# A change to a kernel

A Trainium2 kernel in raw Bass. Each change is traced through the code before it is run; then its result is given, and at the end why.

## The inputs

From the reference program:

~~~python
kernel_name = 'mk_conv_seq_d1_conv_nchw16_5d5294'
~~~

The reference program's inputs, by name, type and shape:

~~~text
x: float32 [16, 16, 197, 768]
L0_conv_down_w: float32 [192, 768]
L0_conv_down_b: float32 [192]
L0_conv_ldw_w: float32 [192, 1, 3, 3]
L0_conv_lpw_w: float32 [192, 192]
L0_conv_lnorm_g: float32 [192]
L0_conv_lnorm_b: float32 [192]
L0_conv_tdw_w: float32 [192, 1, 3]
L0_conv_tpw_w: float32 [192, 192]
L0_conv_tmlp_w1: float32 [384, 192]
L0_conv_tmlp_b1: float32 [384]
L0_conv_tmlp_w2: float32 [192, 384]
L0_conv_tmlp_b2: float32 [192]
L0_conv_tnorm_g: float32 [192]
L0_conv_tnorm_b: float32 [192]
L0_conv_attn_in_w: float32 [576, 192]
L0_conv_attn_in_b: float32 [576]
L0_conv_attn_out_w: float32 [192, 192]
L0_conv_attn_out_b: float32 [192]
L0_conv_aproj_w: float32 [192, 192]
L0_conv_aproj_b: float32 [192]
L0_conv_anorm_g: float32 [192]
L0_conv_anorm_b: float32 [192]
L0_conv_gate_w1: float32 [192, 384]
L0_conv_gate_b1: float32 [192]
L0_conv_gate_w2: float32 [576, 192]
L0_conv_gate_b2: float32 [576]
L0_conv_up_w: float32 [768, 192]
L0_conv_up_b: float32 [768]
L0_conv_cls_w: float32 [768, 192]
L0_conv_cls_b: float32 [768]
~~~

## The kernel

This version passes the check below. Parts that the changes do not touch are left out, as marked.

~~~python
from contextlib import ExitStack
import concourse.bass as bass
from concourse import mybir
F32 = mybir.dt.float32
U32 = mybir.dt.uint32
ACT = mybir.ActivationFunctionType
ALU = mybir.AluOpType
AX = mybir.AxisListType
B, T, SIDE, C, A = 16, 16, 14, 768, 192
HW = SIDE * SIDE
PT = 2 * HW
HA = A // 2
KC = C // 128
PAIRS = T // 2
NPAIR = B * PAIRS
HID = 2 * A
KH = HID // 128
TOPK, HEADS = 8, 4
DH = A // HEADS
NANC = T * TOPK
EPS = 1e-5
PITCH = SIDE + 1
FP = PITCH * PITCH
GUARD = PITCH + 1
# ... lines 25 to 49 left out
def after(engine, clip, step):
    steps = CHAIN[engine]
    return clip * len(steps) + (steps.index(step) + 1)
def build(nc, xp, xcls, wdown, w96, wsetup, wcls, w2, aout, v96, v48, v128, consts, out, outcls):
    ds = bass.ds
    with ExitStack() as ctx:
        def sb(name, shape, dt=F32):
            return ctx.enter_context(nc.sbuf_tensor(name, shape, dt))
        def sem(name):
            return ctx.enter_context(nc.semaphore(name))
        WD = sb("WD", [128, KC, A])
# ... lines 61 to 65 left out
        VH = sb("VH", [DH, 3, HEADS])
        VP = sb("VP", [128, KH + 2 * KC])
        CST = sb("CST", [128, 2, 128])
        ONES = sb("ONES", [HA, 128])
        EPSC = sb("EPSC", [HA, 1])
# ... lines 71 to 74 left out
        def vec(name):
            a, m = V96[name]
            return VA[:, a:a + m]
        LPW, UP, AIN = wt("lpw", A), wt("up", C), wt("attn_in", 3 * A)
        APR, GW1, GW2 = wt("aproj", A), wt("gate1", A), wt("gate2", 3 * A)
        LDW = vec("ldw").rearrange("p (h k) -> p h k", k=9)
        TDW = vec("tdw").rearrange("p (h k) -> p h k", k=3)
        IDENT, MASK = CST[:, 0, :], CST[:, 1, :]
        XA = sb("XA", [128, KC, PT])
        XC = sb("XC", [128, KC, PT])
        PH = sb("PH", [HA, 2, GUARD + 4 * FP + 2])
        DL = sb("DL", [HA, 2, T + 2, HW])
        NRM = sb("NRM", [HA, 4, PAIRS, PT])
        CV = sb("CV", [HA, 2, 2 * FP])
        TV = sb("TV", [HA, 2, PT])
# ... lines 90 to 95 stand in the diff
        RY = sb("RY", [HA, 2, PT])
        RT = sb("RT", [HA, 2, PT])
        FT = sb("FT", [HA, 2, PT])
        FU = sb("FU", [HA, 2, 2, PT])
        FS = sb("FS", [HA, 2, B * T])
        MX = sb("MX", [1, 2, TOPK])
# ... lines 102 to 108 stand in the diff
        VV = sb("VV", [NANC, A])
        S = sb("S", [NANC, HEADS, NANC])
        ST = sb("ST", [NANC, HEADS, NANC])
        SM = sb("SM", [NANC, 3, HEADS])
        OH = sb("OH", [DH, HEADS, NANC])
        A1 = sb("A1", [HA, 2, NANC])
        A2 = sb("A2", [HA, 2, NANC])
        XCN = sb("XCN", [HA, 2, NANC])
        ASQ = sb("ASQ", [HA, 2, NANC])
        AY = sb("AY", [HA, NANC])
        AT = sb("AT", [HA, NANC])
        Z = sb("Z", [HA, 2, NANC])
        GIN = sb("GIN", [HA, 4])
        GH = sb("GH", [HA, 2])
        GT = sb("GT", [HA, 6])
        GM = sb("GM", [HA, 2])
        GG = sb("GG", [HA, 6])
        GB = sb("GB", [HA, 6])
        GC = sb("GC", [HA, 2])
        PS = ctx.enter_context(nc.psum_tensor("PS", [128, 8, 512], F32))
# ... lines 129 to 134 left out
        xa_loaded = [sem(f"xa_loaded{h}") for h in range(2)]
        xc_loaded = [sem(f"xc_loaded{h}") for h in range(2)]
        stored = [sem(f"stored{h}") for h in range(2)]
# ... lines 138 to 143 stand in the diff
        topk_step = sem("topk_step")
        gathered = sem("gathered")
        conv_taps = sem("conv_taps")
        conv_gelu = sem("conv_gelu")
        tconv_taps = sem("tconv_taps")
        tconv_gelu = sem("tconv_gelu")
# ... lines 150 to 160 left out
        newton_a = sem("newton_a")
# ... lines 162 to 164 left out
        weighted = sem("weighted")
        fused = sem("fused")
        scattered = sem("scattered")
        up_done = sem("up_done")
        resid = sem("resid")
        chain_pe = sem("chain_pe")
        chain_act = sem("chain_act")
        chain_dve = sem("chain_dve")
# ... lines 173 to 183 left out
        def halves(bank, n=PT, p=HA):
            return PS[0:p, bank:bank + 2, 0:n]
        def ph_base(slot):
            return GUARD + slot * (2 * FP)
# ... lines 188 to 190 left out
        def frame2(tile, start):
            v = tile[:, :, ds(start, FP)]
            return v.rearrange("p h (r c) -> p h r c", c=PITCH)[:, :, 0:SIDE, 0:SIDE]
        def rows(tile, half, start):
            v = tile[:, half, ds(start, SPAN)]
            return v.rearrange("p (r c) -> p r c", c=PITCH)[:, :, 0:SIDE]
# ... lines 197 to 237 left out
        def _(pe):
            setup = XC[0:HA].rearrange("p k n -> p (k n)")
            TPW = setup[:, 0:2 * A].rearrange("p (h c) -> p h c", h=2)
# ... lines 241 to 243 left out
            for m in range(2):
                for h in range(2):
                    mm = nc.tensor.matmul(PS[0:HA, m, 0:HID], TPW[:, h, HA * m:HA * m + HA], W1T[:, h, :],
                                          start=(h == 0), stop=(h == 1))
                mm.then_inc(setup_pe, 1)
            b2 = vec("mlp_b2")
            for h in range(2):
                mm = nc.tensor.matmul(PS[0:HA, 2, 0:1], ONES[:, 0:HA], b2[:, h:h + 1], start=(h == 0), stop=(h == 1))
            mm.then_inc(setup_pe, 1)
            pe.sem_inc(xa_used, 2)
            for done in (w1_done, w2_done, stats_done):
# ... lines 255 to 263 stand in the diff
                        mm = nc.tensor.matmul(PS[0:HA, m, 0:PT], WD[:, k, HA * m:HA * m + HA], XA[:, k, :],
# ... lines 265 to 270 stand in the diff
                for m in range(2):
                    for h in range(2):
                        mm = nc.tensor.matmul(PS[0:HA, 2 + m, 0:PT], LPW[:, h, HA * m:HA * m + HA], GL[:, h, :],
                                              start=(h == 0), stop=(h == 1))
                mm.then_inc(lpw_done, 1)
            def salience(s):
# ... lines 277 to 288 stand in the diff
                    mm.then_inc(w1_done, 1)
            def transition(s):
                pe.wait_ge(local_out, s + 1)
                for k in range(KH):
                    pe.wait_ge(h_ready, KH * s + (KH + k + 1))
                    for m in range(2):
# ... lines 295 to 355 stand in the diff
                for m in range(2):
                    for q in range(4):
# ... lines 358 to 403 stand in the diff
            pe.wait_ge(cls_mean, 1)
            WC = XC[0:HA].rearrange("p k n -> p (k n)")[:, 0:2 * C].rearrange("p (h n) -> p h n", h=2)
            for m in range(KC):
                pe.wait_ge(resid, KC * NPAIR + 2)
                if m >= 2:
                    pe.wait_ge(cls_out, m - 1)
                for h in range(2):
                    mm = nc.tensor.matmul(PS[:, 4 + m % 2, 0:B * T], WC[:, h, 128 * m:128 * m + 128], FS[:, h, :],
                                          start=(h == 0), stop=(h == 1))
                mm.then_inc(cls_mm, 1)
        @block.scalar
        def _(act):
# ... lines 416 to 421 left out
            def take_ph(s, j):
                act.wait_ge(xa_used, 2 * s + 4)
                act.wait_ge(gathered, s)
                hold(act, delta_ready, 2 * s)
                for h in range(2):
                    nc.scalar.activation(window(PH, h, ph_base(j & 1)),
                                         PS[0:HA, h, 0:PT].rearrange("p (f r c) -> p f r c", f=2, c=SIDE),
                                         ACT.Identity, bias=vec("down_b")[:, h:h + 1]).then_inc(ph_ready, 1)
            def take_abs(s, b, j):
                act.wait_ge(delta_ready, 2 * s + 2)
                hold(act, abs_summed, s)
                for h in range(2):
                    nc.scalar.activation(AD[:, h, :], DL[:, h, ds(2 * j + 1, 2), :].rearrange("p f n -> p (f n)"), ACT.Abs,
                                         accum_out=DPS[:, h, b & 1, ds(j, 1)]).then_inc(abs_ready, 1)
            def take_local(s, j):
                act.wait_ge(lpw_done, s + 1)
                hold(act, fused, s + 1)
                nc.scalar.activation(NRM[:, 0:2, j, :], halves(2), ACT.Identity).then_inc(local_out, 1)
                act.wait_ge(local_out, s + 1)
                hold(act, sq_summed, 2 * s + 1)
                nc.scalar.activation(SQ[:], NRM[:, 0:2, j, :], ACT.Square).then_inc(sq_ready, 1)
            def gelus(s):
                act.wait_ge(tconv_taps, 6 * s + 6)
                nc.scalar.activation(TV[:], TV[:], ACT.Gelu).then_inc(tconv_gelu, 1)
                act.wait_ge(w2_done, s + 1)
                for m in range(KH):
                    act.wait_ge(w1_done, KH * s + (m + 2))
                    nc.scalar.activation(H1[:, m, :], PS[:, (0, 1, 6)[m], 0:PT], ACT.Gelu,
                                         bias=VP[:, m:m + 1]).then_inc(h_ready, 1)
            def take_transition(s, j):
                hold(act, w2_done, s + 2)
                for h in range(2):
                    nc.scalar.activation(NRM[:, 2 + h, j, :], PS[0:HA, 2 + h, 0:PT], ACT.Identity,
                                         bias=vec("mlp_b2")[:, h:h + 1]).then_inc(trans_out, 1)
# ... lines 456 to 458 left out
            def conv_gelus(s):
                act.wait_ge(conv_taps, 18 * s + 18)
                act.wait_ge(lpw_done, s)
                for h in range(2):
                    nc.scalar.activation(GL[:, h, :].rearrange("p (f r c) -> p f r c", f=2, c=SIDE),
                                         window(CV, h, 0), ACT.Gelu).then_inc(conv_gelu, 1)
            def rsqrts(s):
                act.wait_ge(stats_done, s + 2)
                act.wait_ge(normed, s + 1)
# ... lines 468 to 519 stand in the diff
            pool.memset(DL[:, :, 0, :], 0.0).then_inc(consts_set, 1)
            pool.memset(DL[:, :, T + 1, :], 0.0).then_inc(consts_set, 1)
            for done in (gathered, sq_summed, scattered):
                pool.sem_inc(done, 1)
            pool.wait_ge(consts_set, 4)
            def sum_abs(s):
                pool.wait_ge(abs_ready, 2 * s + 2)
                pool.wait_ge(sal_ready, s)
                nc.gpsimd.tensor_tensor(ADS[:], AD[:, 0, :], AD[:, 1, :], ALU.add).then_inc(abs_summed, 1)
            def sum_squares(s, n):
# ... lines 530 to 554 stand in the diff
            sum_abs(0)
            gather(0, 0, 0)
            with pool.Fori(1, PAIRS) as j:
# ... lines 558 to 561 left out
            with pool.Fori(1, B) as b:
# ... lines 563 to 580 left out
        def _(dve):
# ... lines 582 to 597 left out
            for h in range(2):
                v.tensor_scalar(LPW[:, h, :], LPW[:, h, :], WM[0:HA, h:h + 1], None, ALU.subtract)
            for k in range(KH):
                v.tensor_scalar(W2[:, k, :], W2[:, k, :], WM[:, 2 + k:3 + k], None, ALU.subtract).then_inc(setup_dve, 1)
            dve.wait_ge(setup_pe, 3)
            v.tensor_tensor(vec("mlp_b2"), vec("mlp_b2"), PS[0:HA, 2, 0:1].to_broadcast([HA, 2]), ALU.subtract).then_inc(setup_dve, 1)
            def delta(s, b, j):
                dve.wait_ge(ph_ready, 2 * s + 2)
                here = ph_base(j & 1)
                before = here if isinstance(j, int) and j == 0 else ph_base(1 - (j & 1)) + FP
# ... lines 608 to 613 stand in the diff
                for k in range(3):
                    for h in range(2):
                        src = DL[:, h, ds(2 * j + k, 2), :].rearrange("p f n -> p (f n)")
                        if k == 0:
                            tap = v.tensor_scalar(TV[:, h, :], src, TDW[:, h, 0:1], None, ALU.mult)
                        else:
                            dve.wait_ge(tconv_taps, 6 * s + (2 * k + h - 1))
# ... lines 621 to 636 stand in the diff
            def frame_sums(k):
                dve.wait_ge(scattered, k + 2)
                v.tensor_reduce(FS[:, :, ds(2 * k, 2)], FU[:, k & 1, :, :].rearrange("p h (f n) -> p h f n", f=2), AX.X, ALU.add)
            def residual(k, m):
                dve.wait_ge(up_done, KC * k + (m + 1 + 2 * KC))
                if m % HK == 0:
                    dve.wait_ge(xc_loaded[m // HK], 16 * k + 16)
                v.scalar_tensor_tensor(out=XC[:, m, :], in0=PS[:, 4 + m % 2, 0:PT], scalar=VP[:, KH + m:KH + m + 1],
                                       in1=XC[:, m, :], op0=ALU.add, op1=ALU.add).then_inc(resid, 1)
            def topk(s):
                hold(dve, sal_ready, s + 1)
                for f in range(2):
                    sal = PS[0:1, 7, f * HW:(f + 1) * HW]
                    v.max(MX[:, f, :], sal).then_inc(topk_step, 1)
                for f in range(2):
                    sal = PS[0:1, 7, f * HW:(f + 1) * HW]
                    hold(dve, topk_step, 5 * s + 2)
                    v.max_index(IDN[:, f * TOPK:(f + 1) * TOPK], MX[:, f, :], sal).then_inc(topk_step, 1)
                dve.wait_ge(topk_step, 5 * s + 4)
# ... lines 656 to 661 stand in the diff
                for h in range(2):
                    dve.wait_ge(weighted, 2 * k + (h + 1))
                    last = v.scalar_tensor_tensor(out=FU[:, k & 1, h, :], in0=NRM[:, h, j, :], scalar=GG[:, h:h + 1],
                                                  in1=FT[:, h, :], op0=ALU.mult, op1=ALU.add)
                last.then_inc(fused, 1)
            def finalize(s, j):
                dve.wait_ge(rs_square, s + 1)
                v.scalar_tensor_tensor(out=RT[:], in0=halves(6), scalar=EPSC[:], in1=RT[:],
                                       op0=ALU.add, op1=ALU.mult).then_inc(newton_a, 1)
                dve.wait_ge(newton_a, s + 2)
                v.tensor_scalar(RT[:], RT[:], -0.5, 1.5, ALU.mult, ALU.add).then_inc(newton_b, 1)
                dve.wait_ge(newton_b, s + 1)
                v.tensor_tensor(RY[:], RY[:], RT[:], ALU.mult).then_inc(newton_c, 1)
                dve.wait_ge(newton_c, s + 1)
                for n in range(2):
# ... lines 677 to 793 stand in the diff
            for m in range(KC):
                dve.wait_ge(cls_mm, m + 1)
                v.scalar_tensor_tensor(out=XK[:, m, :], in0=PS[:, 4 + m % 2, 0:B * T],
                                       scalar=VP[:, KH + KC + m:KH + KC + m + 1], in1=XK[:, m, :],
                                       op0=ALU.add, op1=ALU.add).then_inc(cls_out, 1)
# ... lines 799 to 842 left out
~~~

## The check

Each version is built for the chip and then run in the instruction-level simulator with its race detector on. The run must end, and the outputs must be finite and agree with the reference within bounds. A version can fail by a data race, a semaphore race, a deadlock, NaN or inf, wrong values, a read of memory that it has not written, or a refusal by the build. The simulator fills memory that was never written with NaN and refuses most reads of bytes that still belong to an earlier tile.

## Change 1, to the kernel above

~~~diff
--- before.py
+++ after.py
@@ -90,6 +90,7 @@
         GL = sb("GL", [HA, 2, PT])
         H1 = sb("H1", [128, KH, PT])
         AD = sb("AD", [HA, 2, PT])
+        PD = sb("PD", [HA, 2, 2, PT])
         ADS = sb("ADS", [HA, PT])
         SQ = sb("SQ", [HA, 2, PT])
         SQS = sb("SQS", [HA, 2, PT])
@@ -102,7 +103,7 @@
         IDN = sb("IDN", [1, 2 * TOPK], U32)
         IDX = sb("IDX", [1, 2 * PAIRS, 2 * TOPK], U32)
         DPS = sb("DPS", [HA, 2, 2, PAIRS])
-        G = sb("G", [HA, 2, 4, NANC])
+        G = sb("G", [HA, 2, 2, NANC])
         TOK = sb("TOK", [HA, 2, NANC])
         QH = sb("QH", [DH, HEADS, NANC])
         KHD = sb("KHD", [DH, HEADS, NANC])
@@ -138,6 +139,7 @@
         xa_used = sem("xa_used")
         ph_ready = sem("ph_ready")
         delta_ready = sem("delta_ready")
+        ph_delta = sem("ph_delta")
         abs_ready = sem("abs_ready")
         abs_summed = sem("abs_summed")
         sal_ready = sem("sal_ready")
@@ -255,9 +257,10 @@
                 pe.sem_inc(done, 1)
             pe.wait_ge(setup_act, 1)
             pe.wait_ge(setup_dve, 7)
-            def down(s):
+            def down_start(s):
                 pe.wait_ge(h_ready, KH * s)
-                for k in range(KC):
+            def down_blocks(s, blocks):
+                for k in blocks:
                     if k % HK == 0:
                         pe.wait_ge(xa_loaded[k // HK], 16 * s + 16)
                     for m in range(2):
@@ -265,6 +268,9 @@
                                               start=(k == 0), stop=(k == KC - 1))
                     if k % HK == HK - 1:
                         mm.then_inc(xa_used, 1)
+            def down(s):
+                down_start(s)
+                down_blocks(s, range(KC))
             def local(s):
                 pe.wait_ge(conv_gelu, 2 * s + 2)
                 pe.wait_ge(trans_out, 2 * s + 1)
@@ -277,12 +283,13 @@
                 pe.wait_ge(abs_summed, s + 1)
                 pe.wait_ge(newton_a, s)
                 nc.tensor.matmul(PS[0:1, 7, 0:PT], ONES[:, 0:1], ADS[:], start=True, stop=True).then_inc(sal_ready, 1)
-            def hidden(s, with_a):
-                pe.wait_ge(tconv_gelu, s + 1)
-                if with_a:
-                    pe.wait_ge(ph_ready, 2 * s + 4)
-                pe.wait_ge(newton_a, s + 1)
-                for m in range(KH):
+            def hidden(s, blocks=range(KH), with_a=True):
+                if blocks[0] == 0:
+                    pe.wait_ge(tconv_gelu, s + 1)
+                    if with_a:
+                        pe.wait_ge(ph_ready, 2 * s + 4)
+                    pe.wait_ge(newton_a, s + 1)
+                for m in blocks:
                     for h in range(2):
                         mm = nc.tensor.matmul(PS[:, (0, 1, 6)[m], 0:PT], W1P[:, h, 128 * m:128 * m + 128], TV[:, h, :],
                                               start=(h == 0), stop=(h == 1))
@@ -295,61 +302,72 @@
                         mm = nc.tensor.matmul(PS[0:HA, 2 + m, 0:PT], W2[:, k, HA * m:HA * m + HA], H1[:, k, :],
                                               start=(k == 0), stop=(k == KH - 1))
                 mm.then_inc(w2_done, 1)
-            def stats(s, with_a):
+            def stats(s, with_a=True):
                 for n in range(2):
                     pe.wait_ge(sq_summed, 2 * s + (n + 2))
                     if n and with_a:
                         pe.wait_ge(topk_step, 5 * s + 10)
                     mm = nc.tensor.matmul(PS[0:HA, 6 + n, 0:PT], ONES[:, 0:HA], SQS[:, n, :], start=True, stop=True)
                 mm.then_inc(stats_done, 1)
-            def up(k):
+            def up_block(k, m):
+                pe.wait_ge(resid, KC * k + (m + 1))
+                for h in range(2):
+                    mm = nc.tensor.matmul(PS[:, 4 + m % 2, 0:PT], UP[:, h, 128 * m:128 * m + 128],
+                                          FU[:, k & 1, h, :], start=(h == 0), stop=(h == 1))
+                mm.then_inc(up_done, 1)
+            def up(k, s=None):
                 pe.wait_ge(scattered, k + 2)
                 for m in range(KC):
-                    pe.wait_ge(resid, KC * k + (m + 1))
-                    for h in range(2):
-                        mm = nc.tensor.matmul(PS[:, 4 + m % 2, 0:PT], UP[:, h, 128 * m:128 * m + 128],
-                                              FU[:, k & 1, h, :], start=(h == 0), stop=(h == 1))
-                    mm.then_inc(up_done, 1)
-            def chain(c):
+                    up_block(k, m)
+                    if s is not None and m == 1:
+                        salience(s)
+            def heads(c):
                 pe.wait_ge(resid, KC * PAIRS * c + 2)
                 pe.wait_ge(chain_dve, after("dve", c, "tok"))
                 for part in range(2):
                     for hd in range(HEADS):
                         col = part * A + hd * DH
                         for h in range(2):
-                            mm = nc.tensor.matmul(PS[0:DH, 4 + part, hd * NANC:(hd + 1) * NANC],
-                                                  AIN[:, h, col:col + DH], TOK[:, h, :], start=(h == 0), stop=(h == 1))
+                            mm = nc.tensor.matmul(PS[0:DH, 4 + part, hd * NANC:(hd + 1) * NANC], AIN[:, h, col:col + DH],
+                                                  TOK[:, h, :], start=(h == 0), stop=(h == 1))
                 mm.then_inc(chain_pe, 1)
+            def values(c):
                 pe.wait_ge(chain_dve, after("dve", c, "q"))
                 for h in range(2):
                     mm = nc.tensor.matmul(PS[:, 4, 0:A], TOK[:, h, :], AIN[:, h, 2 * A:3 * A], start=(h == 0), stop=(h == 1))
                 mm.then_inc(chain_pe, 1)
+            def scores(c):
                 pe.wait_ge(chain_dve, after("dve", c, "k"))
                 for hd in range(HEADS):
                     mm = nc.tensor.matmul(PS[:, 5, hd * NANC:(hd + 1) * NANC], QH[:, hd, :], KHD[:, hd, :], start=True, stop=True)
                 mm.then_inc(chain_pe, 1)
+            def turn(c):
                 pe.wait_ge(chain_act, after("act", c, "v"))
                 pe.wait_ge(chain_dve, after("dve", c, "prob"))
                 for hd in range(HEADS):
                     mm = nc.tensor.transpose(PS[:, 4, hd * NANC:(hd + 1) * NANC], S[:, hd, :], IDENT)
                 mm.then_inc(chain_pe, 1)
+            def mix(c):
                 pe.wait_ge(chain_dve, after("dve", c, "turned"))
                 for hd in range(HEADS):
                     mm = nc.tensor.matmul(PS[0:DH, 5, hd * NANC:(hd + 1) * NANC], VV[:, hd * DH:(hd + 1) * DH], ST[:, hd, :],
                                           start=True, stop=True)
                 mm.then_inc(chain_pe, 1)
+            def attn_out(c):
                 pe.wait_ge(chain_dve, after("dve", c, "mixed"))
                 for m in range(2):
                     for hd in range(HEADS):
                         mm = nc.tensor.matmul(PS[0:HA, 4, m * NANC:(m + 1) * NANC], AOUT[:, hd, HA * m:HA * m + HA],
                                               OH[:, hd, :], start=(hd == 0), stop=(hd == HEADS - 1))
                 mm.then_inc(chain_pe, 1)
+            def anchors(c):
                 pe.wait_ge(chain_dve, after("dve", c, "out"))
                 for m in range(2):
                     for h in range(2):
                         mm = nc.tensor.matmul(PS[0:HA, 5, m * NANC:(m + 1) * NANC], APR[:, h, HA * m:HA * m + HA],
                                               A1[:, h, :], start=(h == 0), stop=(h == 1))
                 mm.then_inc(chain_pe, 1)
+            def mean_gate1(c):
                 pe.wait_ge(chain_dve, after("dve", c, "ap_scaled"))
                 for h in range(2):
                     nc.tensor.matmul(PS[0:HA, 4, 0:NANC], ONES[:, 0:HA], A2[:, h, :], start=(h == 0), stop=(h == 1))
@@ -358,46 +376,78 @@
                         mm = nc.tensor.matmul(PS[0:HA, 4, 256 + m:257 + m], GW1[:, q, HA * m:HA * m + HA],
                                               GIN[:, q:q + 1], start=(q == 0), stop=(q == 3))
                 mm.then_inc(chain_pe, 1)
+            def anchor_var(c):
                 pe.wait_ge(chain_act, after("act", c, "square"))
                 for h in range(2):
                     mm = nc.tensor.matmul(PS[0:HA, 5, 0:NANC], ONES[:, 0:HA], ASQ[:, h, :], start=(h == 0), stop=(h == 1))
                 mm.then_inc(chain_pe, 1)
+            def gate2(c):
                 pe.wait_ge(chain_act, after("act", c, "gelu"))
                 for q in range(6):
                     for h in range(2):
                         mm = nc.tensor.matmul(PS[0:HA, 4, 300 + q:301 + q], GW2[:, h, HA * q:HA * q + HA], GH[:, h:h + 1],
                                               start=(h == 0), stop=(h == 1))
                 mm.then_inc(chain_pe, 1)
-            def back(s, with_a):
-                hidden(s, with_a)
-                transition(s)
-                stats(s, with_a)
             down(0)
             salience(0)
-            with pe.Fori(1, PAIRS) as j:
+            down(1)
+            local(0)
+            salience(1)
+            hidden(0)
+            transition(0)
+            with pe.Fori(2, PAIRS) as j:
                 down(j)
+                stats(j - 2)
                 local(j - 1)
                 salience(j)
-                back(j - 1, True)
+                hidden(j - 1)
+                transition(j - 1)
             with pe.Fori(1, B) as b:
-                s = b * PAIRS
-                down(s)
+                s, c = b * PAIRS, b - 1
+                heads(c)
+                down_start(s)
+                down_blocks(s, (0, 1))
+                values(c)
+                scores(c)
+                down_blocks(s, (2, 3, 4, 5))
+                turn(c)
+                stats(s - 2)
+                mix(c)
                 local(s - 1)
+                attn_out(c)
                 salience(s)
-                back(s - 1, True)
-                chain(b - 1)
+                hidden(s - 1, (0,))
+                anchors(c)
+                hidden(s - 1, (1, 2))
+                mean_gate1(c)
+                transition(s - 1)
+                anchor_var(c)
+                gate2(c)
                 with pe.Fori(1, PAIRS) as j:
                     s = b * PAIRS + j
                     down(s)
+                    stats(s - 2)
                     local(s - 1)
-                    up(s - (PAIRS + 1))
-                    salience(s)
-                    back(s - 1, True)
+                    up(s - (PAIRS + 1), s)
+                    hidden(s - 1)
+                    transition(s - 1)
                 up(b * PAIRS - 1)
-            s = NPAIR - 1
+            s, c = NPAIR - 1, B - 1
+            heads(c)
+            values(c)
+            scores(c)
+            stats(s - 1, False)
             local(s)
-            back(s, False)
-            chain(B - 1)
+            turn(c)
+            mix(c)
+            hidden(s, (0, 1, 2), False)
+            attn_out(c)
+            transition(s)
+            anchors(c)
+            mean_gate1(c)
+            stats(s, False)
+            anchor_var(c)
+            gate2(c)
             with pe.Fori(NPAIR - PAIRS, NPAIR) as k:
                 up(k)
             pe.wait_ge(cls_loaded, 32)
@@ -468,52 +518,79 @@
                 nc.scalar.activation(RY[:], halves(6), ACT.Abs_reciprocal_sqrt, bias=EPSC[:]).then_inc(rs_first, 1)
                 act.wait_ge(rs_first, s + 1)
                 nc.scalar.activation(RT[:], RY[:], ACT.Square).then_inc(rs_square, 1)
-            def chain(c):
+            def take_values(c):
                 act.wait_ge(chain_pe, after("pe", c, "v"))
                 nc.scalar.activation(VV[:], PS[:, 4, 0:A], ACT.Identity).then_inc(chain_act, 1)
+            def attn_exp(c):
                 act.wait_ge(chain_dve, after("dve", c, "shifted"))
                 nc.scalar.activation(S[:], S[:], ACT.Exp).then_inc(chain_act, 1)
+            def anchor_squares(c):
                 act.wait_ge(chain_dve, after("dve", c, "centred"))
                 nc.scalar.activation(ASQ[:], XCN[:], ACT.Square).then_inc(chain_act, 1)
+            def gate_gelu(c):
                 act.wait_ge(chain_dve, after("dve", c, "gate1"))
                 nc.scalar.activation(GH[:], GH[:], ACT.Gelu).then_inc(chain_act, 1)
+            def gate_exp(c):
                 act.wait_ge(chain_dve, after("dve", c, "gshift"))
                 nc.scalar.activation(GT[:], GT[:], ACT.Exp).then_inc(chain_act, 1)
+            def anchor_rsqrt(c):
                 act.wait_ge(chain_pe, after("pe", c, "var"))
                 nc.scalar.activation(AY[:], PS[0:HA, 5, 0:NANC], ACT.Abs_reciprocal_sqrt, bias=EPSC[:]).then_inc(chain_act, 1)
                 act.wait_ge(chain_act, after("act", c, "rsqrt"))
                 nc.scalar.activation(AT[:], AY[:], ACT.Square).then_inc(chain_act, 1)
-            def back(s, j):
-                take_local(s, j)
-                gelus(s)
-                take_transition(s, j)
             take_ph(0, 0)
             take_abs(0, 0, 0)
             conv_gelus(0)
-            with act.Fori(1, PAIRS) as j:
+            take_ph(1, 1)
+            take_abs(1, 0, 1)
+            take_local(0, 0)
+            gelus(0)
+            take_transition(0, 0)
+            conv_gelus(1)
+            with act.Fori(2, PAIRS) as j:
                 take_ph(j, j)
+                rsqrts(j - 2)
                 take_abs(j, 0, j)
-                back(j - 1, j - 1)
+                take_local(j - 1, j - 1)
+                gelus(j - 1)
+                take_transition(j - 1, j - 1)
                 conv_gelus(j)
-                rsqrts(j - 1)
             with act.Fori(1, B) as b:
-                s = b * PAIRS
+                s, c = b * PAIRS, b - 1
+                take_values(c)
+                attn_exp(c)
                 take_ph(s, 0)
+                rsqrts(s - 2)
                 take_abs(s, b, 0)
-                back(s - 1, PAIRS - 1)
+                take_local(s - 1, PAIRS - 1)
+                gelus(s - 1)
+                anchor_squares(c)
+                gate_gelu(c)
+                take_transition(s - 1, PAIRS - 1)
                 conv_gelus(s)
-                chain(b - 1)
-                rsqrts(s - 1)
+                gate_exp(c)
+                anchor_rsqrt(c)
                 with act.Fori(1, PAIRS) as j:
                     s = b * PAIRS + j
                     take_ph(s, j)
+                    rsqrts(s - 2)
                     take_abs(s, b, j)
-                    back(s - 1, j - 1)
+                    take_local(s - 1, j - 1)
+                    gelus(s - 1)
+                    take_transition(s - 1, j - 1)
                     conv_gelus(s)
-                    rsqrts(s - 1)
-            back(NPAIR - 1, PAIRS - 1)
-            chain(B - 1)
-            rsqrts(NPAIR - 1)
+            s, c = NPAIR - 1, B - 1
+            take_values(c)
+            attn_exp(c)
+            rsqrts(s - 1)
+            take_local(s, PAIRS - 1)
+            gelus(s)
+            take_transition(s, PAIRS - 1)
+            anchor_squares(c)
+            gate_gelu(c)
+            rsqrts(s)
+            gate_exp(c)
+            anchor_rsqrt(c)
         @block.gpsimd
         def _(pool):
             pool.memset(PH[:], 0.0).then_inc(consts_set, 1)
@@ -530,25 +607,22 @@
                 pool.wait_ge(sq_ready, 2 * s + (n + 1))
                 pool.wait_ge(stats_done, s + 1)
                 nc.gpsimd.tensor_tensor(SQS[:, n, :], SQ[:, 0, :], SQ[:, 1, :], ALU.add).then_inc(sq_summed, 1)
+            def tokens(k):
+                for f in range(2):
+                    yield f, nc.values_load_multi_w_load_instructions(
+                        IDX[0:1, k & (2 * PAIRS - 1), f * TOPK:(f + 1) * TOPK], engines=[pool.engine],
+                        min_val=0, max_val=HW - 1)[1]
             def gather(s, b, j):
                 pool.wait_ge(topk_step, 5 * s + 5)
-                for f in range(2):
-                    for r in range(TOPK):
-                        token = pool.value_load(IDX[0:1, s & (2 * PAIRS - 1), f * TOPK + r:f * TOPK + r + 1],
-                                                min_val=0, max_val=HW - 1)
-                        row = (token * 4682) >> 16
-                        col = (2 * j + f) * TOPK + r
-                        nc.gpsimd.tensor_copy(G[:, b & 1, 0:2, ds(col, 1)],
-                                              PH[:, :, ds(token + row + ((j & 1) * (2 * FP) + (GUARD + f * FP)), 1)])
-                        last = nc.gpsimd.tensor_copy(G[:, b & 1, 2:4, ds(col, 1)],
-                                                     DL[:].rearrange("p h f n -> p h (f n)")[:, :, ds(token + (2 * j + (f + 1)) * HW, 1)])
+                for f, frame in tokens(s):
+                    for r, token in enumerate(frame):
+                        last = nc.gpsimd.tensor_copy(G[:, b & 1, :, ds((2 * j + f) * TOPK + r, 1)],
+                                                     PD[:, s & 1, :, ds(token + f * HW, 1)])
                 last.then_inc(gathered, 1)
             def scatter(k, j):
                 pool.wait_ge(fused, k + (PAIRS + 1))
-                for f in range(2):
-                    for r in range(TOPK):
-                        token = pool.value_load(IDX[0:1, k & (2 * PAIRS - 1), f * TOPK + r:f * TOPK + r + 1],
-                                                min_val=0, max_val=HW - 1)
+                for f, frame in tokens(k):
+                    for r, token in enumerate(frame):
                         at = FU[:, k & 1, :, ds(token + f * HW, 1)]
                         last = nc.gpsimd.tensor_tensor(at, at, Z[:, :, ds((2 * j + f) * TOPK + r, 1)], ALU.add)
                 last.then_inc(scattered, 1)
@@ -608,6 +682,14 @@
                 for f, prev in ((0, before), (1, here)):
                     v.tensor_tensor(DL[:, :, ds(2 * j + 1 + f, 1), :].rearrange("p h f (r c) -> p h (f r) c", c=SIDE),
                                     frame2(PH, here + f * FP), frame2(PH, prev), ALU.subtract).then_inc(delta_ready, 1)
+            def anchor_source(s, j):
+                dve.wait_ge(gathered, s)
+                for f in range(2):
+                    dve.wait_ge(delta_ready, 2 * s + (f + 1))
+                    v.tensor_tensor(PD[:, s & 1, :, f * HW:(f + 1) * HW].rearrange("p h (r c) -> p h r c", c=SIDE),
+                                    frame2(PH, ph_base(j & 1) + f * FP),
+                                    DL[:, :, ds(2 * j + 1 + f, 1), :].rearrange("p h f (r c) -> p h (f r) c", c=SIDE),
+                                    ALU.add).then_inc(ph_delta, 1)
             def tconv(s, j, with_a=True):
                 dve.wait_ge(w1_done, KH * s + 1)
                 dve.wait_ge(delta_ready, 2 * s + (4 if with_a else 2))
@@ -621,16 +703,17 @@
                             tap = v.scalar_tensor_tensor(out=TV[:, h, :], in0=src, scalar=TDW[:, h, k:k + 1],
                                                          in1=TV[:, h, :], op0=ALU.mult, op1=ALU.add)
                         tap.then_inc(tconv_taps, 1)
-            def conv_tap(s, j, k):
-                off = (k // 3 - 1) * PITCH + (k % 3 - 1)
-                for h in range(2):
-                    src, dst = rows(PH, h, ph_base(j & 1) + off), rows(CV, h, 0)
+            def conv_taps_of(s, j, first, last):
+                for step in range(first, last):
+                    k, h = step // 2, step % 2
+                    src = rows(PH, h, ph_base(j & 1) + (k // 3 - 1) * PITCH + (k % 3 - 1))
+                    dst = rows(CV, h, 0)
                     if k == 0:
                         if h == 0:
                             dve.wait_ge(conv_gelu, 2 * s)
                         tap = v.tensor_scalar(dst, src, LDW[:, h, 0:1], None, ALU.mult)
                     else:
-                        dve.wait_ge(conv_taps, 18 * s + (2 * k + h - 1))
+                        dve.wait_ge(conv_taps, 18 * s + (step - 1))
                         tap = v.scalar_tensor_tensor(out=dst, in0=src, scalar=LDW[:, h, k:k + 1], in1=dst,
                                                      op0=ALU.mult, op1=ALU.add)
                     tap.then_inc(conv_taps, 1)
@@ -656,6 +739,7 @@
                 v.tensor_copy(IDX[0:1, s & (2 * PAIRS - 1), :], IDN[:]).then_inc(topk_step, 1)
             def fuse(k, j):
                 dve.wait_ge(up_done, KC * k + KC)
+                dve.wait_ge(fused, k + PAIRS)
                 for h in range(2):
                     v.tensor_scalar(FT[:, h, :], NRM[:, 2 + h, j, :], GG[:, 2 + h:3 + h], GC[:, h:h + 1],
                                     ALU.mult, ALU.add).then_inc(weighted, 1)
@@ -677,117 +761,158 @@
                     last = v.tensor_tensor(NRM[:, 2 * n:2 * n + 2, j, :], NRM[:, 2 * n:2 * n + 2, j, :],
                                            RY[:, n:n + 1, :].to_broadcast([HA, 2, PT]), ALU.mult)
                 last.then_inc(normed, 1)
-            def chain(c):
-                def done(instruction, step):
-                    instruction.then_inc(chain_dve, 1)
-                    dve.wait_ge(chain_dve, after("dve", c, step))
-                done(v.tensor_reduce(GIN[:, 0:2], DPS[:, :, c & 1, :], AX.X, ALU.add), "dp")
-                done(v.tensor_scalar(GIN[:, 0:2], GIN[:, 0:2], 1.0 / (T * HW), None, ALU.mult), "dp_scaled")
+            def link(instruction, c, step):
+                instruction.then_inc(chain_dve, 1)
+                dve.wait_ge(chain_dve, after("dve", c, step))
+            def clip_delta(c):
+                link(v.tensor_reduce(GIN[:, 0:2], DPS[:, :, c & 1, :], AX.X, ALU.add), c, "dp")
+                link(v.tensor_scalar(GIN[:, 0:2], GIN[:, 0:2], 1.0 / (T * HW), None, ALU.mult), c, "dp_scaled")
                 dve.wait_ge(gathered, PAIRS * c + (PAIRS + 1))
-                done(v.tensor_tensor(TOK[:], G[:, c & 1, 0:2, :], G[:, c & 1, 2:4, :], ALU.add), "tok")
+                link(v.tensor_copy(TOK[:], G[:, c & 1, :, :]), c, "tok")
+            def take_heads(c):
                 dve.wait_ge(chain_pe, after("pe", c, "qk"))
                 for part, dst, step in ((0, QH, "q"), (1, KHD, "k")):
-                    done(v.tensor_tensor(dst[:], PS[0:DH, 4 + part, 0:HEADS * NANC].rearrange("p (h n) -> p h n", h=HEADS),
-                                         VH[:, part, :].unsqueeze(2).to_broadcast([DH, HEADS, NANC]), ALU.add), step)
+                    link(v.tensor_tensor(dst[:], PS[0:DH, 4 + part, 0:HEADS * NANC].rearrange("p (h n) -> p h n", h=HEADS),
+                                         VH[:, part, :].unsqueeze(2).to_broadcast([DH, HEADS, NANC]), ALU.add), c, step)
+            def softmax_top(c):
                 dve.wait_ge(chain_pe, after("pe", c, "scores"))
-                done(v.scalar_tensor_tensor(out=S[:], in0=PS[:, 5, 0:HEADS * NANC].rearrange("p (h n) -> p h n", h=HEADS),
+                link(v.scalar_tensor_tensor(out=S[:], in0=PS[:, 5, 0:HEADS * NANC].rearrange("p (h n) -> p h n", h=HEADS),
                                             scalar=float(DH) ** -0.5,
                                             in1=MASK.unsqueeze(1).to_broadcast([NANC, HEADS, NANC]),
-                                            op0=ALU.mult, op1=ALU.add), "masked")
-                done(v.tensor_reduce(SM[:, 0, :], S[:], AX.X, ALU.max), "max")
-                done(v.tensor_tensor(S[:], S[:], SM[:, 0, :].unsqueeze(2).to_broadcast([NANC, HEADS, NANC]),
-                                     ALU.subtract), "shifted")
+                                            op0=ALU.mult, op1=ALU.add), c, "masked")
+                link(v.tensor_reduce(SM[:, 0, :], S[:], AX.X, ALU.max), c, "max")
+                link(v.tensor_tensor(S[:], S[:], SM[:, 0, :].unsqueeze(2).to_broadcast([NANC, HEADS, NANC]),
+                                     ALU.subtract), c, "shifted")
+            def softmax_end(c):
                 dve.wait_ge(chain_act, after("act", c, "exp"))
-                done(v.tensor_reduce(SM[:, 1, :], S[:], AX.X, ALU.add), "sum")
-                done(v.reciprocal(SM[:, 2, :], SM[:, 1, :]), "recip")
-                done(v.tensor_tensor(S[:], S[:], SM[:, 2, :].unsqueeze(2).to_broadcast([NANC, HEADS, NANC]),
-                                     ALU.mult), "prob")
+                link(v.tensor_reduce(SM[:, 1, :], S[:], AX.X, ALU.add), c, "sum")
+                link(v.reciprocal(SM[:, 2, :], SM[:, 1, :]), c, "recip")
+                link(v.tensor_tensor(S[:], S[:], SM[:, 2, :].unsqueeze(2).to_broadcast([NANC, HEADS, NANC]),
+                                     ALU.mult), c, "prob")
+            def take_turned(c):
                 dve.wait_ge(chain_pe, after("pe", c, "turned"))
-                done(v.tensor_copy(ST[:], PS[:, 4, 0:HEADS * NANC].rearrange("p (h n) -> p h n", h=HEADS)), "turned")
+                link(v.tensor_copy(ST[:], PS[:, 4, 0:HEADS * NANC].rearrange("p (h n) -> p h n", h=HEADS)), c, "turned")
+            def take_mixed(c):
                 dve.wait_ge(chain_pe, after("pe", c, "mixed"))
-                done(v.tensor_tensor(OH[:], PS[0:DH, 5, 0:HEADS * NANC].rearrange("p (h n) -> p h n", h=HEADS),
-                                     VH[:, 2, :].unsqueeze(2).to_broadcast([DH, HEADS, NANC]), ALU.add), "mixed")
-                for bank, dst, bias, step in ((4, A1, "out_b", "out"), (5, A2, "proj_b", "anchor")):
-                    dve.wait_ge(chain_pe, after("pe", c, step))
-                    done(v.tensor_tensor(dst[:], PS[0:HA, bank, 0:2 * NANC].rearrange("p (h n) -> p h n", h=2),
-                                         vec(bias).unsqueeze(2).to_broadcast([HA, 2, NANC]), ALU.add), step)
-                done(v.tensor_reduce(GIN[:, 2:4], A2[:], AX.X, ALU.add), "ap")
-                done(v.tensor_scalar(GIN[:, 2:4], GIN[:, 2:4], 1.0 / NANC, None, ALU.mult), "ap_scaled")
+                link(v.tensor_tensor(OH[:], PS[0:DH, 5, 0:HEADS * NANC].rearrange("p (h n) -> p h n", h=HEADS),
+                                     VH[:, 2, :].unsqueeze(2).to_broadcast([DH, HEADS, NANC]), ALU.add), c, "mixed")
+            def take_projected(c, bank, dst, bias, step):
+                dve.wait_ge(chain_pe, after("pe", c, step))
+                link(v.tensor_tensor(dst[:], PS[0:HA, bank, 0:2 * NANC].rearrange("p (h n) -> p h n", h=2),
+                                     vec(bias).unsqueeze(2).to_broadcast([HA, 2, NANC]), ALU.add), c, step)
+            def take_anchors(c):
+                take_projected(c, 5, A2, "proj_b", "anchor")
+                link(v.tensor_reduce(GIN[:, 2:4], A2[:], AX.X, ALU.add), c, "ap")
+                link(v.tensor_scalar(GIN[:, 2:4], GIN[:, 2:4], 1.0 / NANC, None, ALU.mult), c, "ap_scaled")
+            def centre(c):
                 dve.wait_ge(chain_pe, after("pe", c, "mean_gate1"))
-                done(v.tensor_tensor(XCN[:], A2[:], PS[0:HA, 4, 0:NANC].unsqueeze(1).to_broadcast([HA, 2, NANC]),
-                                     ALU.subtract), "centred")
-                done(v.tensor_tensor(GH[:], vec("gate_b1"), PS[0:HA, 4, 256:258], ALU.add), "gate1")
+                link(v.tensor_tensor(XCN[:], A2[:], PS[0:HA, 4, 0:NANC].unsqueeze(1).to_broadcast([HA, 2, NANC]),
+                                     ALU.subtract), c, "centred")
+                link(v.tensor_tensor(GH[:], vec("gate_b1"), PS[0:HA, 4, 256:258], ALU.add), c, "gate1")
+            three = [HA, 3, 2]
+            g3 = GT[:].rearrange("p (g h) -> p g h", h=2)
+            def gates_top(c):
                 dve.wait_ge(chain_pe, after("pe", c, "gate2"))
-                done(v.tensor_tensor(GT[:], vec("gate_b2"), PS[0:HA, 4, 300:306], ALU.add), "gate2")
-                done(v.tensor_tensor(GM[:], GT[:, 0:2], GT[:, 2:4], ALU.max), "gmax1")
-                done(v.tensor_tensor(GM[:], GM[:], GT[:, 4:6], ALU.max), "gmax2")
-                three = [HA, 3, 2]
-                g3 = GT[:].rearrange("p (g h) -> p g h", h=2)
-                done(v.tensor_tensor(g3, g3, GM[:].unsqueeze(1).to_broadcast(three), ALU.subtract), "gshift")
+                link(v.tensor_tensor(GT[:], vec("gate_b2"), PS[0:HA, 4, 300:306], ALU.add), c, "gate2")
+                link(v.tensor_tensor(GM[:], GT[:, 0:2], GT[:, 2:4], ALU.max), c, "gmax1")
+                link(v.tensor_tensor(GM[:], GM[:], GT[:, 4:6], ALU.max), c, "gmax2")
+                link(v.tensor_tensor(g3, g3, GM[:].unsqueeze(1).to_broadcast(three), ALU.subtract), c, "gshift")
+            def gates_end(c):
                 dve.wait_ge(chain_act, after("act", c, "gate_exp"))
-                done(v.tensor_tensor(GM[:], GT[:, 0:2], GT[:, 2:4], ALU.add), "gsum1")
-                done(v.tensor_tensor(GM[:], GM[:], GT[:, 4:6], ALU.add), "gsum2")
-                done(v.reciprocal(GM[:], GM[:]), "grecip")
-                done(v.tensor_tensor(g3, g3, GM[:].unsqueeze(1).to_broadcast(three), ALU.mult), "gates")
-                done(v.tensor_tensor(GG[:], GT[:], vec("gain"), ALU.mult), "gains")
-                done(v.tensor_tensor(GB[:], GT[:], vec("beta"), ALU.mult), "betas")
-                done(v.tensor_tensor(GC[:], GB[:, 0:2], GB[:, 2:4], ALU.add), "const1")
-                done(v.tensor_tensor(GC[:], GC[:], GB[:, 4:6], ALU.add), "const2")
+                link(v.tensor_tensor(GM[:], GT[:, 0:2], GT[:, 2:4], ALU.add), c, "gsum1")
+                link(v.tensor_tensor(GM[:], GM[:], GT[:, 4:6], ALU.add), c, "gsum2")
+                link(v.reciprocal(GM[:], GM[:]), c, "grecip")
+                link(v.tensor_tensor(g3, g3, GM[:].unsqueeze(1).to_broadcast(three), ALU.mult), c, "gates")
+                link(v.tensor_tensor(GG[:], GT[:], vec("gain"), ALU.mult), c, "gains")
+                link(v.tensor_tensor(GB[:], GT[:], vec("beta"), ALU.mult), c, "betas")
+                link(v.tensor_tensor(GC[:], GB[:, 0:2], GB[:, 2:4], ALU.add), c, "const1")
+                link(v.tensor_tensor(GC[:], GC[:], GB[:, 4:6], ALU.add), c, "const2")
+            def anchor_norm(c):
                 dve.wait_ge(chain_act, after("act", c, "rsqrt_sq"))
-                done(v.scalar_tensor_tensor(out=AT[:], in0=PS[0:HA, 5, 0:NANC], scalar=EPSC[:], in1=AT[:],
-                                            op0=ALU.add, op1=ALU.mult), "newton1")
-                done(v.tensor_scalar(AT[:], AT[:], -0.5, 1.5, ALU.mult, ALU.add), "newton2")
-                done(v.tensor_tensor(AY[:], AY[:], AT[:], ALU.mult), "newton3")
+                link(v.scalar_tensor_tensor(out=AT[:], in0=PS[0:HA, 5, 0:NANC], scalar=EPSC[:], in1=AT[:],
+                                            op0=ALU.add, op1=ALU.mult), c, "newton1")
+                link(v.tensor_scalar(AT[:], AT[:], -0.5, 1.5, ALU.mult, ALU.add), c, "newton2")
+                link(v.tensor_tensor(AY[:], AY[:], AT[:], ALU.mult), c, "newton3")
                 dve.wait_ge(scattered, PAIRS * c + 1)
-                done(v.tensor_tensor(Z[:], XCN[:], AY[:].unsqueeze(1).to_broadcast([HA, 2, NANC]), ALU.mult), "znorm")
-                done(v.tensor_tensor(Z[:], Z[:], GG[:, 4:6].unsqueeze(2).to_broadcast([HA, 2, NANC]), ALU.mult), "z")
-            def finish_and_conv(k, s, j):
+                link(v.tensor_tensor(Z[:], XCN[:], AY[:].unsqueeze(1).to_broadcast([HA, 2, NANC]), ALU.mult), c, "znorm")
+                link(v.tensor_tensor(Z[:], Z[:], GG[:, 4:6].unsqueeze(2).to_broadcast([HA, 2, NANC]), ALU.mult), c, "z")
+            def front(s, b, j):
+                delta(s, b, j)
+                anchor_source(s, j)
+            def finish(k):
                 frame_sums(k)
                 for m in range(KC):
                     residual(k, m)
-                    if s is not None:
-                        conv_tap(s, j, m)
-                if s is not None:
-                    for m in range(KC, 9):
-                        conv_tap(s, j, m)
-            delta(0, 0, 0)
+            front(0, 0, 0)
             topk(0)
-            for m in range(9):
-                conv_tap(0, 0, m)
-            with dve.Fori(1, PAIRS) as j:
-                delta(j, 0, j)
+            conv_taps_of(0, 0, 0, 18)
+            front(1, 0, 1)
+            tconv(0, 0)
+            topk(1)
+            conv_taps_of(1, 1, 0, 18)
+            with dve.Fori(2, PAIRS) as j:
+                front(j, 0, j)
                 tconv(j - 1, j - 1)
+                finalize(j - 2, j - 2)
                 topk(j)
-                for m in range(9):
-                    conv_tap(j, j, m)
-                finalize(j - 1, j - 1)
+                conv_taps_of(j, j, 0, 18)
             with dve.Fori(1, B) as b:
-                s = b * PAIRS
-                delta(s, b, 0)
+                s, c = b * PAIRS, b - 1
+                clip_delta(c)
+                take_heads(c)
+                softmax_top(c)
+                softmax_end(c)
+                take_turned(c)
+                front(s, b, 0)
+                take_mixed(c)
                 tconv(s - 1, PAIRS - 1)
+                take_projected(c, 4, A1, "out_b", "out")
+                finalize(s - 2, PAIRS - 2)
+                take_anchors(c)
                 topk(s)
-                for m in range(9):
-                    conv_tap(s, 0, m)
-                chain(b - 1)
+                centre(c)
+                conv_taps_of(s, 0, 0, 8)
+                gates_top(c)
+                conv_taps_of(s, 0, 8, 18)
+                gates_end(c)
+                anchor_norm(c)
                 fuse(s - PAIRS, 0)
-                finalize(s - 1, PAIRS - 1)
                 with dve.Fori(1, PAIRS) as j:
                     s = b * PAIRS + j
-                    delta(s, b, j)
+                    k = s - (PAIRS + 1)
+                    front(s, b, j)
                     tconv(s - 1, j - 1)
-                    finish_and_conv(s - (PAIRS + 1), s, j)
-                    topk(s)
+                    finalize(s - 2, (j + (PAIRS - 2)) & (PAIRS - 1))
+                    frame_sums(k)
+                    for m in range(KC):
+                        residual(k, m)
+                        conv_taps_of(s, j, m, m + 1)
+                        if m == 3:
+                            topk(s)
+                    conv_taps_of(s, j, KC, 18)
                     fuse(s - PAIRS, j)
-                    finalize(s - 1, j - 1)
-                finish_and_conv(b * PAIRS - 1, None, None)
-            tconv(NPAIR - 1, PAIRS - 1, False)
-            chain(B - 1)
+                finish(b * PAIRS - 1)
+            s, c = NPAIR - 1, B - 1
+            clip_delta(c)
+            take_heads(c)
+            softmax_top(c)
+            softmax_end(c)
+            finalize(s - 1, PAIRS - 2)
+            take_turned(c)
+            tconv(s, PAIRS - 1, False)
+            take_mixed(c)
+            take_projected(c, 4, A1, "out_b", "out")
+            take_anchors(c)
+            centre(c)
+            finalize(s, PAIRS - 1)
+            gates_top(c)
+            gates_end(c)
+            anchor_norm(c)
             fuse(NPAIR - PAIRS, 0)
-            finalize(NPAIR - 1, PAIRS - 1)
             with dve.Fori(1, PAIRS) as j:
                 fuse(NPAIR - PAIRS + j, j)
-                finish_and_conv(NPAIR - PAIRS - 1 + j, None, None)
-            finish_and_conv(NPAIR - 1, None, None)
+                finish(NPAIR - PAIRS - 1 + j)
+            finish(NPAIR - 1)
             v.tensor_scalar(FS[:], FS[:], 1.0 / HW, None, ALU.mult).then_inc(cls_mean, 1)
             XK = XA[:].rearrange("p k n -> p (k n)")[:, 0:KC * B * T].rearrange("p (k n) -> p k n", k=KC)
             dve.wait_ge(cls_loaded, 32)
~~~

### Trace

1. The diff, hunk by hunk.
- New SBUF tile `PD` [96, 2, 2, 392]; `G` shrinks to [96, 2, 2, 128].
- New semaphore `ph_delta`.
- PE: `down`, `hidden`, `up` and `chain` are split into pieces; `stats` lags two pairs; chain pieces interleave (banks 0 to 7).
- ACT: `chain` is split; `rsqrts(s - 2)` follows `take_ph(s)`.
- Pool: `tokens` loads 8 indices per frame; `gather` reads `PD` instead of `PH` and `DL`.
- DVE: new `anchor_source` writes `PD`; `conv_taps_of` counts in steps; `fuse` gains `wait_ge(fused, k + PAIRS)`; `finalize` lags two pairs; "tok" becomes a copy.

2. `PD`, written by DVE, read by Pool. The writer ends in `.then_inc(ph_delta, 1)`. No printed line waits on `ph_delta`. `gather` has one wait, `pool.wait_ge(topk_step, 5 * s + 5)`. Does that order the read after the write? For s = 0 the DVE order is `delta`, `anchor_source` (two adds), `topk(0)`. The value 5 comes from the `IDX` copy, a later instruction on DVE. For s = 0 no semaphore chain passes through the adds: `sal_ready` comes from `abs_summed`, `abs_ready`, `delta_ready`, none of which waits for `anchor_source`. The Trainium skill, page "PSUM — Partial Sum Buffer", states that the VectorE queue is strict FIFO and that an increment attached to an engine instruction fires on its completion. Five DVE instructions follow the last add before Pool is released, and the copy itself waits `topk_step >= 5s + 4`. The kernel uses the same form in `last.then_inc(normed, 1)` and `last.then_inc(fused, 1)`, where one increment covers two instructions. The edge holds if a later DVE completion covers earlier DVE writes; it is a possible report, not a certain one.

3. `PD` reuse. Slot `s & 1` was last read by `gather(s - 2)`. `gathered` starts at 1 and `gather(n)` raises it to n + 2, so `dve.wait_ge(gathered, s)` is exactly the end of `gather(s - 2)`. For s = 2 the value is 2, after `gather(0)`. Closed. The `DL` read is covered by `delta_ready >= 2s + f + 1`, the `PH` read by `ph_ready` in `delta`. Indices: `token + f * HW` is at most 195 + 196 = 391 < 392; the `G` column is at most 15·8 + 7 = 127. The sum PH + DL equals the old "tok" add.

4. `PH` overwrite. `take_ph(s)` writes slot `j & 1`, last read by `anchor_source(s - 2)`, the taps of s − 2 and `delta(s - 1)`. `hold(act, delta_ready, 2 * s)` needs `delta(s - 1)`, issued after those readers; `gathered >= s` also holds. The body of `hold` is left out.

5. `SQ`, `SQS` and the lagged stats. `stats_done` starts at 1, so `sum_squares(s, n)` with `stats_done >= s + 1` needs `stats(s - 1)`. PE issues `stats(s - 1)` in trip s + 1, after `down(s + 1)`. Is there a cycle through Pool? `take_local(s)` squares in ACT trip s + 1; `sum_squares(s, 0)` then needs `stats(s - 1)`, which needs `topk_step >= 5(s-1) + 10`, that is `topk(s)`, done in DVE trip s, and `sq_summed >= 2s + 1`, from `sum_squares(s - 1, 1)`. All lie earlier. The Pool loop order (lines 558 to 580) is left out. Every printed need of `stats(s - 1)` is pair s or older, so the printed lines give no cycle.

6. Banks 6 and 7. Sequence for trip j = 2: `stats(0)` writes 6 and 7; `rsqrts(0)` waits `stats_done >= 2`; `finalize(0)` reads both and raises `newton_a`. Its own wait `newton_a >= s + 2` shows a start value of 1, so `finalize(n)` gives n + 2. `salience(s)` writes bank 7 and waits `newton_a >= s`: that is `finalize(s - 2)`, the reader of `stats(s - 2)` issued just before it. For s = 2 the value is 2. `hidden(s - 1)` writes bank 6 and waits `newton_a >= s`, the same instruction. Both constants fit the new lag. Does `stats(s - 2)` overwrite bank 6 while the Gelu of `hidden(s - 3 + 1)` reads it? `down_start(s)` waits `h_ready >= 3s`; with the offset of KH seen in `transition`, that is `gelus(s - 2)` complete. Bank 7 was read by `topk(s - 1)`, covered by `5(s-2) + 10 = 5(s-1) + 5`. In the tail `stats(126, False)` drops that wait, yet `topk(127)` reads bank 7: PE has passed `scores(c)`, which waits on DVE "k", issued after `topk(127)` and after "tok", which waits for `gathered` and so for `topk_step`. Closed by that chain.

7. Inner trip, cycle search, b = 1, j = 1, s = 9, k = 0. DVE: `front(9)`, `tconv(8)`, `finalize(7)`, `frame_sums(0)`, residuals. PE: `down(9)`, `stats(7)`, `local(8)`, `up` blocks 0 and 1, `salience(9)`, blocks 2 to 5. `tconv(8)` needs `w1_done >= 25`, from `hidden(7)`. `finalize(7)` needs `rsqrts(7)`, behind `take_ph(9)` only. `salience(9)` needs `take_abs(9)` and `finalize(7)`, both ahead of the residuals. `topk(9)` follows `residual(0, 3)`, which needs block 3, issued after `salience`. `take_local(8)` holds on `fused >= 9`; with a start of PAIRS, read from `scatter`'s `k + PAIRS + 1`, that is `fuse(0)`, done the trip before. `fuse(k)` waiting `fused >= k + 8` is `fuse(k - 1)`. No cycle.

8. `finalize` against `fuse` on `NRM`. `fuse(s - PAIRS, j)` reads slot j. Slot 7 of clip 0 is normalised by `finalize(7, (1 + 6) & 7 = 7)` at s = 9, read by `fuse(7)` at s = 15. Slot 6 is normalised in the clip head. In the tail `finalize(127, 7)` precedes `fuse(120)`. For j = 2 the index is 8 & 7 = 0, pair 8, written by `take_local(8, 0)` after `fuse(0)`. Indices agree.

9. Clip head, s = 8, c = 0. `heads` needs "tok", needing `gathered >= 9`, `gather(7)`. `values` needs "q"; ACT `take_values`, `attn_exp` precede `take_ph(8)`, which needs `down_blocks` (2..5), behind `scores` only. `turn` needs "prob"; `stats(6)` needs `topk(7)`; `mix` needs "turned". `local(7)`, `attn_out` need `conv_gelus(7)` and "mixed". `salience(8)` needs `finalize(6)`, behind "out". `anchors` follows `hidden(7, (0,))`, needing `tconv_gelu`, from `gelus(7)`, reachable. `anchor_squares` follows `gelus(7)`, needing all of `hidden(7)`, issued before `mean_gate1`. `gates_top` needs `gate2`, needing `gate_gelu`; `conv_gelus(8)` needs 18 taps, issued before `gates_end`. The step order per engine matches the old chain, so `after` values stand. `down`'s open groups sit in banks 0 and 1, the interleaved `start=True` matmuls in 4 and 5.

10. Bank 4 and 5 pairs. `gate2` writes bank 4 after "gelu", which follows "centred" and "gate1". `anchor_var` writes bank 5 after "square". The first `up` block waits for `scatter`, hence `fuse`, after `anchor_norm`. Tap counts: step n waits `18s + n − 1`, the tap two back, same half.

11. Weighing. No cycle, index or bank fault follows from the printed lines. The riskiest new access is Pool's read of `PD`, closed only by `pool.wait_ge(topk_step, 5 * s + 5)` through later DVE instructions; a race there is possible. The new multi-load builder and the Pool order are unseen. The forecast is a pass.

Verdict before the run: it passes the check (chance of passing: 57 in 100).

### Result

The version passed the check.

## Why change 1 passed

A near version failed with a data race:

~~~text
RaceCondition: Single-core race (core 0)
WRITE(FT) without proper synchronization with prior op READ(FT) which is DVE instruction #6775, but this WRITE is only synchronized with DVE instructions through #6774.
Prior Instruction I-5589 : DVE TensorScalarPtr wait:S[weighted]>=241 out=[dt.float32@FU_set:[[1568, 96], [1, 392]]] in=[dt.float32@NRM_set:[[12544, 96], [1, 392]], dt.float32@GG_set:[[6, 96], [1, 1]], dt.float32@FT_set:[[784, 96], [1, 392]]] op0=AluOpType.mult reverse0=False op1=AluOpType.add reverse1=False apply_transpose=False is_tensor_scalar_addr=False is_scalar_tensor_tensor=True is_tensor_tensor_scan=False negate_second_output=False 
[cut]
~~~

From that version to this one:

~~~diff
--- before.py
+++ after.py
@@ -740,4 +740,5 @@
             def fuse(k, j):
                 dve.wait_ge(up_done, KC * k + KC)
+                dve.wait_ge(fused, k + PAIRS)
                 for h in range(2):
                     v.tensor_scalar(FT[:, h, :], NRM[:, 2 + h, j, :], GG[:, 2 + h:3 + h], GC[:, h:h + 1],
~~~

The weakest place was `fuse`, which writes `FT` with `tensor_scalar` and reads it with `scalar_tensor_tensor`, all on DVE. The change moves `finalize` away from behind `fuse`, so `fuse(NPAIR - PAIRS, 0)` is now followed directly by `fuse(NPAIR - PAIRS + j, j)` at j = 1. Before, `finalize(NPAIR - 1, PAIRS - 1)` stood between them, and its wait `dve.wait_ge(newton_a, s + 2)` is on a DVE instruction issued after both reads of `FT`.

The near version lacked `dve.wait_ge(fused, k + PAIRS)`. Its message names a read of `FT` waiting `weighted>=241`, which is `2 * k + (h + 1)` at k = 120, h = 0; the message is cut before it prints the write, and the next write of `FT` in the printed DVE order is the first one of `fuse(121)`.

The rule comes from the message: queue order on DVE is not enough, the write must be synchronized through the reading instruction, and it reached only #6774 of #6775. `scatter` waits `fused >= k + (PAIRS + 1)` for `fuse(k)`, so 121 + 8 = 129 is the increment on the last read of `fuse(120)`, and it covers both reads. The Trainium skill, page "VectorE: DVE Perf Modes", measures stale data for read-after-write on one engine. Harm on a chip: not run.

The trace in hindsight. The trace missed the real risk: step 7 treated `fused >= k + 8` as a cycle question and never named `FT`. Steps 3 and 5 to 10 decided the forecast.

The trace's counts hold on a recount.

The result settles, for the simulator, the Pool read of `PD` behind `topk_step` (steps 2, 11) and the new load builder. Steps 4 and 5 rested on the left-out `hold` and Pool order; steps 6 and 7 on inferred start values of `newton_a`, `h_ready` and `fused`.

To carry over. When a reordering removes a routine that stood between two calls on one engine, check each scratch tile those calls share for a semaphore wait that covers the earlier call's reads (or an explicit drain after them) ahead of the later call's writes, in the tail as well as in the loop.
